# Gated two-way cross-attention with residual, then top-1 routed expert layer

A Trainium2 kernel in raw Bass, and a series of changes to it. Each change is traced through the code, then its result is given.

`attend` walks 8 batches of 512 rows: batch 0 and batch 7 stand outside the loop, and `Fori(1, B - 1)` covers batches 1 to 6. PE, ACT, DVE and Pool follow one step list. Within the run of batch b, steps with `rel` -1 finish batch b - 1 (`M`, `NT`, `LG`, `RK`) and steps with `rel` 1 prepare batch b + 1 (`XS`, `XD`, `CD`, `XT`, `CT`). SP moves rows, PE multiplies and transposes into PSUM banks, ACT and DVE read those banks, and Pool normalises rows and scatters token ids into `list_dram`. Inside a block, every order between engines, and between dependent instructions of DVE or Pool, rests on semaphores whose counts only grow, such as `x1_done`, `stats_stored`, `listed` and the chain counts behind `then`. `run_experts` then gathers the listed rows through a ring of 3 buffers and applies the expert that each tile belongs to.

## The inputs

The reference program's inputs, by name, type and shape:

~~~text
x: float32 [8, 512, 512]
ctx_1024: float32 [8, 512, 512]
g_xattn: float32 [1]
g_ffn: float32 [1]
L0_xattn_Wq_c: float32 [512, 512]
L0_xattn_bq_c: float32 [512]
L0_xattn_Wk_s: float32 [512, 512]
L0_xattn_bk_s: float32 [512]
L0_xattn_Wv_s: float32 [512, 512]
L0_xattn_bv_s: float32 [512]
L0_xattn_Wq_s: float32 [512, 512]
L0_xattn_bq_s: float32 [512]
L0_xattn_Wk_c: float32 [512, 512]
L0_xattn_bk_c: float32 [512]
L0_xattn_Wv_c: float32 [512, 512]
L0_xattn_bv_c: float32 [512]
L0_xattn_Wg: float32 [512, 1024]
L0_xattn_bg: float32 [512]
L0_ffn_router_w: float32 [512, 8]
L0_ffn_router_b: float32 [8]
L0_ffn_expert_w: float32 [8, 512, 512]
L0_ffn_expert_b: float32 [8, 512]
~~~

## The kernel

This version passes the check below. Parts that the changes do not touch are left out, as marked.

~~~python
from contextlib import ExitStack
import concourse.bass as bass
from concourse import mybir
from concourse.alu_op_type import AluOpType as ALU
F32 = mybir.dt.float32
F32R = mybir.dt.float32r
BF16 = mybir.dt.bfloat16
I32 = mybir.dt.int32
ACT = mybir.ActivationFunctionType
AX = mybir.AxisListType.X
P = 128
B, L, H, E = 8, 512, 512, 8
C = H // P
T = L // P
N = B * L
SCALE = float(H) ** -0.5
EPS = 1e-5
HI, LO = 0, 1
PASSES = ((HI, HI), (HI, LO), (LO, HI))
TILES = (N + E * (P - 1)) // P
SLOTS = E * N + TILES * P
ROWX = H + 4
A_X, A_C, CT, XT, WV_S, WV_C, WG_C, WG_S = range(8)
def f32(ap):
    return ap.bitcast(F32)
def gated_attention_and_experts(nc, x, ctx_in, g_xattn, g_ffn, Wq_c, bq_c, Wk_s, bk_s, Wv_s, bv_s,
# ... lines 27 to 31 left out
    x1_dram = nc.dram_tensor("x1_rows", (N + 1, ROWX), F32, kind="Internal").ap()
    list_dram = nc.dram_tensor("token_lists", (SLOTS, 1), I32, kind="Internal").ap()
    with ExitStack() as top:
        def sb(name, shape, dt=F32, stack=top):
            return stack.enter_context(nc.sbuf_tensor(name, shape, dt))
        def ps(name, shape, dt=F32, stack=top):
            return stack.enter_context(nc.psum_tensor(name, shape, dt))
        def sem(name):
            return top.enter_context(nc.semaphore(name))
# ... lines 41 to 61 left out
def product(pe, bank, lhsT, rhs, start=True, stop=True):
# ... lines 63 to 68 left out
    return last
def await_count(engine, carrier, semaphore, count):
    engine.wait_ge(semaphore, count)
    engine.sem_inc(carrier, 1)
def prepare_weights(nc, _sb, _ps, v):
    arena, ident, ones_bf, before_bf = v["arena"], v["ident"], v["ones_bf"], v["before_bf"]
# ... lines 75 to 79 left out
    with ExitStack() as scope:
        def sb(name, shape, dt=F32):
            return scope.enter_context(nc.sbuf_tensor(name, shape, dt))
        def sem(name):
            return scope.enter_context(nc.semaphore(name))
        RAW = 3
# ... lines 86 to 98 left out
        bank = [scope.enter_context(nc.psum_tensor(f"w_bank{i}", [P, 512], F32)) for i in range(4)]
        fold = [scope.enter_context(nc.psum_tensor(f"w_fold{i}", [P, 512], F32)) for i in range(2)]
# ... lines 101 to 115 left out
        def chunks(w):
            return w.rearrange("(c p) h -> p c h", p=P)
        matrices = [v["Wq_c"], v["Wk_s"], v["Wq_s"], v["Wk_c"], v["Wv_s"], v["Wv_c"],
                    Wg[:, 0:H], Wg[:, H:2 * H]]
        def raw_count(j):
            return raw_loaded[j % RAW], 16 * (j // RAW + 1)
        GROUPS = [("A", d, m) for d in range(2) for m in range(C)] + \
# ... lines 123 to 125 left out
            def _(sp):
                for j in range(8):
                    before = j - RAW
                    if 0 <= before < 4:
                        sp.wait_ge(fold_mm, before // 2 + 1)
                        sp.wait_ge(nat_lo, before + 1)
                    elif before >= 4:
                        sp.wait_ge(group_mm, 8 + C * (before - 3))
                    sp.dma_start(raw[:, j % RAW], chunks(matrices[j])).then_inc(raw_loaded[j % RAW], 16)
# ... lines 135 to 171 left out
            def _(pool):
                done = [0]
                def then(ins):
                    done[0] += 1
                    ins.then_inc(pool_chain, 1)
                    pool.wait_ge(pool_chain, done[0])
                then(pool.memset(ident[:], 0.0))
                pool.affine_select(out=ident[:], in_=ident[:], compare_op=ALU.not_equal, fill=1.0, base=0,
                                   pattern=[[-1, P]], channel_multiplier=1).then_inc(consts, 1)
                pool.memset(ones_f[:], 1.0).then_inc(consts, 1)
                pool.memset(fill_i[:], N).then_inc(filled, 1)
                pool.memset(zero_row[:], 0.0).then_inc(filled, 1)
                pool.memset(ones_bf[:], 1.0)
                pool.memset(eps_col[:], EPS)
                pool.memset(minus_half[:], -0.5)
                then(pool.memset(before_bf[:], 1.0))
                pool.affine_select(out=before_bf[:], in_=before_bf[:], compare_op=ALU.is_gt, fill=0.0, base=0,
                                   pattern=[[1, P]], channel_multiplier=-1)
                pool.iota(token_ids[:], pattern=[[P, T]], base=0, channel_multiplier=1)
                pool.iota(rank_i[:], pattern=[[0, T], [-1, E]], base=E, channel_multiplier=0)
                then(pool.iota(list_i[:], pattern=[[N, E]], base=0, channel_multiplier=0))
                pool.tensor_copy(rank_of_e[:], rank_i[:])
                pool.tensor_copy(list_start[:], list_i[:])
                pool.tensor_copy(list_end[:], list_i[:])
# ... lines 196 to 198 left out
                def then(ins):
                    links[0] += 1
                    ins.then_inc(w_chain, 1)
                    dve.wait_ge(w_chain, links[0])
# ... lines 203 to 263 left out
def steps_of_a_batch(first, last):
    def one(kind, rel, d, i):
        return [(kind, rel, d, i)]
    s = []
    s += one("Q", 0, 0, 0) + one("Q", 0, 0, 1) + one("Q", 0, 0, 2)
    prev = (lambda kind, i: one(kind, -1, 0, i)) if not first else (lambda kind, i: [])
    nxt = (lambda kind, i: one(kind, 1, 0, i)) if not last else (lambda kind, i: [])
    s += prev("M", 0) + prev("M", 1) + one("Q", 0, 0, 3) + one("V", 0, 0, 0)
    s += prev("M", 2) + prev("M", 3) + prev("NT", 0)
    for t in range(T):
        s += one("S", 0, 0, t) + prev("LG", t)
        if t < T - 1:
            s += prev("NT", t + 1)
    s += one("V", 0, 0, 1) + one("PT", 0, 0, 0) + one("PT", 0, 0, 1) + prev("RK", 0)
    s += one("U", 0, 0, 0) + one("PT", 0, 0, 2) + one("V", 0, 0, 2) + one("U", 0, 0, 1)
    s += one("PT", 0, 0, 3) + one("V", 0, 0, 3) + one("U", 0, 0, 2) + one("U", 0, 0, 3)
    s += one("Q", 0, 1, 0) + nxt("CD", 0) + one("Q", 0, 1, 1) + nxt("XS", 0) + one("Q", 0, 1, 2) + nxt("XS", 1)
    s += one("Q", 0, 1, 3) + nxt("XD", 0) + one("V", 0, 1, 0) + nxt("XD", 1) + nxt("CT", 0)
    s += one("S", 0, 1, 0) + one("S", 0, 1, 1) + nxt("CD", 1) + nxt("CT", 1)
    s += one("S", 0, 1, 2) + one("S", 0, 1, 3) + nxt("CD", 2) + nxt("CT", 2)
    s += one("V", 0, 1, 1) + one("PT", 0, 1, 0) + one("PT", 0, 1, 1) + one("U", 0, 1, 0) + nxt("CD", 3) + nxt("CT", 3)
    s += one("PT", 0, 1, 2) + one("V", 0, 1, 2) + one("U", 0, 1, 1)
    s += one("PT", 0, 1, 3) + one("V", 0, 1, 3) + one("U", 0, 1, 2) + nxt("XT", 0) + one("U", 0, 1, 3) + nxt("XT", 1)
    s += one("G", 0, 0, 0) + nxt("XS", 2) + one("G", 0, 0, 1) + nxt("XS", 3) + nxt("XD", 2) + nxt("XT", 2)
    s += one("G", 0, 0, 2) + nxt("XD", 3) + nxt("XT", 3) + one("G", 0, 0, 3)
    return s
def steps_before():
    s = []
    for t in range(T):
        s += [("XS", 0, 0, t), ("XD", 0, 0, t), ("CD", 0, 0, t), ("XT", 0, 0, t), ("CT", 0, 0, t)]
    return s
# ... lines 295 to 299 left out
def attend(nc, _sb, _ps, v):
# ... lines 301 to 306 left out
    with ExitStack() as scope:
        def sb(name, shape, dt=F32):
            return scope.enter_context(nc.sbuf_tensor(name, shape, dt))
        def ps(name):
            return scope.enter_context(nc.psum_tensor(name, [P, 512], F32))
        def sem(name):
            return scope.enter_context(nc.semaphore(name))
# ... lines 314 to 317 left out
        probs = sb("probs", [P, T, L])
        x_tile = sb("x_tile", [P, 2, H])
        c_tile = sb("c_tile", [P, H])
        x1_tile = sb("x1_tile", [P, 2, H])
# ... lines 322 to 324 left out
        junk = sb("junk", [P, H], BF16)
        bn_x = sb("bn_x", [P, 6])
        mv_x = sb("mv_x", [P, 2, 2])
        rstd_x = sb("rstd_x", [P, 2])
        bn_1 = sb("bn_1", [P, 6])
        stats = sb("stats", [P, T, 4])
        row_next = sb("row_next", [P, 2, T])
# ... lines 332 to 349 left out
        q_mm, v_mm, s_mm, u_mm, g_mm = sem("q_mm"), sem("v_mm"), sem("s_mm"), sem("u_mm"), sem("g_mm")
        pt_tr, ct_tr, xt_tr, m_tr, nt_tr = sem("pt_tr"), sem("ct_tr"), sem("xt_tr"), sem("m_tr"), sem("nt_tr")
        lg_mm, rk_mm = sem("lg_mm"), sem("rk_mm")
        q_hi, v_hi, u_hi, pt_hi, ct_hi, xt_hi = (sem(n) for n in ("q_hi", "v_hi", "u_hi", "pt_hi", "ct_hi", "xt_hi"))
        q_lo, v_lo, u_lo, pt_lo, ct_lo, xt_lo = (sem(n) for n in ("q_lo", "v_lo", "u_lo", "pt_lo", "ct_lo", "xt_lo"))
        neg_top_ready, exp_done, inv_ready, probs_ready = sem("neg_top_ready"), sem("exp_done"), sem("inv_ready"), sem("probs_ready")
        tanh_done, diff_ready, diff_used, mix_done = sem("tanh_done"), sem("diff_ready"), sem("diff_used"), sem("mix_done")
        nt_copied, x1_done, x1_stats, normed_ready = sem("nt_copied"), sem("x1_done"), sem("x1_stats"), sem("normed_ready")
        x_stats, x_normed, x_dotted, c_dotted = sem("x_stats"), sem("x_normed"), sem("x_dotted"), sem("c_dotted")
        shifted, l_exp_done, one_hot_ready, ranks_read, slots_ready, gate_ready = (
            sem(n) for n in ("shifted", "l_exp_done", "one_hot_ready", "ranks_read", "slots_ready", "gate_ready"))
        ids_ready, listed = sem("ids_ready"), sem("listed")
        x_loaded = [sem("x_loaded0"), sem("x_loaded1")]
        c_loaded = sem("c_loaded")
        res_loaded = [sem("res_loaded0"), sem("res_loaded1")]
        x1_stored = [sem("x1_stored0"), sem("x1_stored1")]
        stats_stored = sem("stats_stored")
        dve_chain, pool_chain = sem("dve_chain"), sem("pool_chain")
        waits_passed, waits_passed_dve = sem("waits_passed_by_pool"), sem("waits_passed_by_dve")
        def per_dir(b, d, i):
            return 8 * b + 4 * d + i + 1
        def per_batch(b, i):
            return 4 * b + i + 1
        def per_slot(b, t):
            return 2 * b + t // 2 + 1
        def tile(i):
            return slice(i * P, (i + 1) * P)
        def keys_of(d):
            return CT if d == 0 else XT
        def queries_of(d):
            return XT if d == 0 else CT
        IN_MM = ("Q", "V", "S", "G")
        IN_TR = ("PT", "CT", "XT", "M", "NT")
        class Banks:
            def __init__(self):
                self.n = {"mm": 0, "tr": 0}
# ... lines 386 to 408 left out
                pe.wait_ge(nt_copied, per_batch(b + rel, i))
        with nc.Block() as block:
            @block.sync
            def _(sp):
                def rows(b, t):
                    return bass.ds(b * L + t * P, P)
                def load_x(b, t, first=False):
                    if not first:
                        sp.wait_ge(xt_tr, per_batch(b, t) - 2)
                        sp.wait_ge(x_dotted, per_batch(b, t) - 2)
                    sp.dma_start(x_tile[:, t % 2], x_rows[rows(b, t), :]).then_inc(x_loaded[t % 2], 16)
                def load_c(b, t, first=False):
                    if not first:
                        sp.wait_ge(ct_tr, per_batch(b, t) - 1)
                        sp.wait_ge(c_dotted, per_batch(b, t) - 1)
                    sp.dma_start(c_tile[:], c_rows[rows(b, t), :]).then_inc(c_loaded, 16)
                def load_residual(b, t, first=False):
                    if not first:
                        sp.wait_ge(x1_stored[t % 2], 16 * (per_slot(b, t) - 1))
                        sp.wait_ge(normed_ready, per_batch(b, t) - 2)
                    sp.dma_start(x1_tile[:, t % 2], x_rows[rows(b, t), :]).then_inc(res_loaded[t % 2], 16)
                def store_x1(b, t):
                    sp.wait_ge(x1_done, per_batch(b, t))
                    sp.dma_start(x1_dram[rows(b, t), 0:H], x1_tile[:, t % 2]).then_inc(x1_stored[t % 2], 16)
                def store_stats(b):
                    sp.wait_ge(gate_ready, b + 1)
                    sp.wait_ge(normed_ready, 4 * b + 4)
                    sp.dma_start(x1_dram[bass.ds(b * L, L), H:ROWX].rearrange("(t p) s -> p t s", p=P),
                                 stats[:]).then_inc(stats_stored, 16)
                def end_batch(b):
                    store_x1(b, 0)
                    store_x1(b, 1)
                    load_residual(b, 2)
                    load_residual(b, 3)
                    store_x1(b, 2)
                    store_x1(b, 3)
                def load_next(b):
                    load_c(b, 0)
                    load_x(b, 0)
                    load_x(b, 1)
                def load_rest(b):
                    for t in (1, 2, 3):
                        load_c(b, t)
                    load_x(b, 2)
                    load_x(b, 3)
                sp.sem_inc(stats_stored, 16)
                load_x(0, 0, first=True)
                load_c(0, 0, first=True)
                load_x(0, 1, first=True)
                load_residual(0, 0, first=True)
                load_residual(0, 1, first=True)
                load_c(0, 1)
                load_x(0, 2)
                load_c(0, 2)
                load_x(0, 3)
                load_c(0, 3)
                load_next(1)
                load_rest(1)
                with sp.Fori(1, B - 1) as b:
                    end_batch(b - 1)
                    load_next(b + 1)
                    store_stats(b - 1)
                    load_residual(b, 0)
                    load_residual(b, 1)
                    load_rest(b + 1)
                end_batch(B - 2)
                store_stats(B - 2)
                load_residual(B - 1, 0)
                load_residual(B - 1, 1)
                end_batch(B - 1)
                store_stats(B - 1)
                for s in range(2):
                    sp.wait_ge(x1_stored[s], 16 * 2 * B)
                sp.wait_ge(stats_stored, 16 * B + 16)
            @block.tensor
            def _(pe):
                held = {"mm": [], "tr": []}
                def take(b, step, before_loop):
                    ring, banks = ("mm", mm_bank) if step[0] in IN_MM else ("tr", tr_bank)
                    groups = held[ring]
                    groups.append((before_loop, step))
                    if len(groups) > 2:
                        ago, prev = groups[-3]
                        wait_readers(pe, b - (before_loop - ago), prev)
                    return banks[(len(groups) - 1) % 2]
                turn = [0, 0]
                def transposes(bank, block_of):
                    for n in range(4):
                        last = pe.transpose(bank[:, tile(n)], block_of(n), ident[:])
                    return last
                def run(b, steps):
                    here = turn[0]
                    for step in steps:
                        kind, rel, d, i = step
                        bb = b + rel
                        if kind in IN_MM + IN_TR:
                            bank = take(b, step, here)
                        if kind == "Q":
                            if i == 0 and d == 0:
                                pe.wait_ge(xt_lo, 4 * b + 4)
                                pe.wait_ge(ct_lo, 4 * b + 4)
                            product(pe, bank[:], lambda a, c: arena[:, A_X + d, a, c, tile(i)],
                                    lambda p, c: arena[:, queries_of(d), p, c]).then_inc(q_mm, 1)
                        elif kind == "V":
                            product(pe, bank[:], lambda a, c: arena[:, keys_of(d), a, c, tile(i)],
                                    lambda p, c: arena[:, WV_S + d, p, c]).then_inc(v_mm, 1)
                        elif kind == "S":
                            if i == 0:
                                pe.wait_ge(q_lo, per_dir(b, d, 3))
                            product(pe, bank[:], lambda a, c: q_pair[:, a, c, tile(i)],
                                    lambda p, c: arena[:, keys_of(d), p, c]).then_inc(s_mm, 1)
                        elif kind == "PT":
                            if i == 0:
                                pe.wait_ge(probs_ready, per_dir(b, d, 3))
                            transposes(bank, lambda n: probs[:, n, tile(i)]).then_inc(pt_tr, 1)
                        elif kind == "U":
                            if i == 0:
                                if not (here == 0 and d == 0):
                                    pe.wait_ge(u_lo, 8 * b + 4 * d)
# ... lines 528 to 547 left out
                        elif kind == "XT":
                            pe.wait_ge(x_normed, per_batch(bb, i))
                            transposes(bank, lambda n: x_tile[:, i % 2, tile(n)]).then_inc(xt_tr, 1)
                        elif kind == "M":
                            if i == 0:
                                pe.wait_ge(mix_done, 4 * bb + 4)
                            transposes(bank, lambda n: probs[:, n, tile(i)]).then_inc(m_tr, 1)
                        elif kind == "NT":
                            pe.wait_ge(normed_ready, per_batch(bb, i))
                            transposes(bank, lambda n: normed[:, tile(n)]).then_inc(nt_tr, 1)
                        elif kind == "LG":
                            if i == 0:
# ... lines 560 to 585 left out
            def _(act):
                banks = Banks()
                def run(b, steps, first=False):
                    for kind, rel, d, i in steps:
# ... lines 590 to 623 left out
                        elif kind == "NT":
                            act.wait_ge(nt_tr, per_batch(bb, i))
                            act.activation(normed_t[:], bank[:].rearrange("p (c t) -> p c t", c=C),
                                           ACT.Copy).then_inc(nt_copied, 1)
# ... lines 628 to 637 left out
            def _(dve):
                banks = Banks()
                chain = {"base": 0, "n": 0}
                def then(ins):
                    chain["n"] += 1
                    ins.then_inc(dve_chain, 1)
                    dve.wait_ge(dve_chain, chain["base"] + chain["n"])
                def bn_ready(ins):
                    then(ins)
                    dve.sem_inc(waits_passed_dve, 1)
                def invert(b, d, i):
                    dve.wait_ge(exp_done, per_dir(b, d, i))
                    dve.reciprocal(p_inv[:, d, i:i + 1], p_sum[:, d, i:i + 1]).then_inc(inv_ready, 1)
# ... lines 651 to 654 left out
                def run(b, steps, main=True):
                    if main:
                        dve.wait_ge(x_dotted, 4 * b + 4)
                        dve.wait_ge(c_dotted, 4 * b + 4)
                        then(dve.tensor_copy(row_const[:], row_next[:]))
                    for kind, rel, d, i in steps:
                        bb = b + rel
                        if kind in IN_MM + IN_TR:
                            bank = banks.take(kind)
                        if kind == "Q":
                            dve.wait_ge(q_hi, per_dir(b, d, i))
                            low(q_pair[:, LO, i], bank[:], q_pair[:, HI, i], c_col[:, d, i:i + 1]).then_inc(q_lo, 1)
                        elif kind == "V":
                            if i == 1:
                                invert(b, d, 3)
                            dve.wait_ge(v_hi, per_dir(b, d, i))
                            low(v_pair[:, i % 2, LO], bank[:], v_pair[:, i % 2, HI]).then_inc(v_lo, 1)
                        elif kind == "S":
                            dve.wait_ge(s_mm, per_dir(b, d, i))
                            then(dve.reduce_max(mx[:, d, i:i + 1], bank[:], axis=AX))
                            then(dve.scalar_tensor_tensor(top_of_row[:, d, i:i + 1], mx[:, d, i:i + 1], SCALE,
                                                          row_const[:, d, i:i + 1], ALU.mult, ALU.add))
                            dve.tensor_tensor(neg_top[:, d, i:i + 1], row_const[:, d, i:i + 1],
                                              top_of_row[:, d, i:i + 1], ALU.subtract).then_inc(neg_top_ready, 1)
                            if i > 0:
                                invert(b, d, i - 1)
                        elif kind == "PT":
                            dve.wait_ge(pt_hi, per_dir(b, d, i))
                            low(pt_pair[:, i % 2, LO], bank[:], pt_pair[:, i % 2, HI]).then_inc(pt_lo, 1)
                        elif kind == "U" and i == T - 1:
                            to = c2s_pair if d == 0 else q_pair
                            for m in range(C):
                                dve.wait_ge(u_hi, per_dir(b, d, m))
                                low(to[:, LO, m], u_bank[m][:], to[:, HI, m], bv_col[:, d, m:m + 1]).then_inc(u_lo, 1)
                        elif kind == "G":
                            dve.wait_ge(tanh_done, per_batch(b, i))
                            dve.wait_ge(diff_ready, per_batch(b, i))
                            mix = probs[:, i]
                            ins = dve.scalar_tensor_tensor(mix, mix, 1.0, diff[:], ALU.add, ALU.mult)
                            ins.then_inc(diff_used, 1)
                            dve.wait_ge(diff_used, per_batch(b, i))
                            then(dve.scalar_tensor_tensor(mix, mix, 0.5, f32(q_pair[:, HI, i]), ALU.mult, ALU.add))
                            dve.tensor_tensor(mix, mix, f32(q_pair[:, LO, i]), ALU.add).then_inc(mix_done, 1)
                        elif kind in ("CT", "XT"):
                            hi, lo, to = (ct_hi, ct_lo, CT) if kind == "CT" else (xt_hi, xt_lo, XT)
                            dve.wait_ge(hi, per_batch(bb, i))
                            low(arena[:, to, LO, :, tile(i)], bank[:].rearrange("p (c t) -> p c t", c=C),
                                arena[:, to, HI, :, tile(i)]).then_inc(lo, 1)
                        elif kind == "XS":
                            dve.wait_ge(x_loaded[i % 2], 16 * per_slot(bb, i))
                            bn_ready(dve.bn_stats(bn_x[:], x_tile[:, i % 2]))
                            dve.bn_aggr(mv_x[:, i % 2], bn_x[:]).then_inc(x_stats, 1)
                            dve.wait_ge(x_stats, per_batch(bb, i))
                        elif kind == "XD":
                            dve.wait_ge(x_normed, per_batch(bb, i))
                            dve.tensor_tensor_reduce(out=junk[:], in0=x_tile[:, i % 2], in1=u_row[:, 0], scale=SCALE,
                                                     scalar=u_const[:, 0:1], op0=ALU.mult, op1=ALU.add,
                                                     accum_out=row_next[:, 0, i:i + 1]).then_inc(x_dotted, 1)
                            dve.wait_ge(x_dotted, per_batch(bb, i))
                        elif kind == "CD":
                            dve.wait_ge(c_loaded, 16 * per_batch(bb, i))
                            dve.tensor_tensor_reduce(out=junk[:], in0=c_tile[:], in1=u_row[:, 1], scale=SCALE,
                                                     scalar=u_const[:, 1:2], op0=ALU.mult, op1=ALU.add,
                                                     accum_out=row_next[:, 1, i:i + 1]).then_inc(c_dotted, 1)
                            dve.wait_ge(c_dotted, per_batch(bb, i))
                        elif kind == "M":
                            dve.wait_ge(res_loaded[i % 2], 16 * per_slot(bb, i))
                            dve.wait_ge(m_tr, per_batch(bb, i))
                            x1 = x1_tile[:, i % 2]
                            dve.scalar_tensor_tensor(x1, bank[:], tanh_g[:, 0:1], x1, ALU.mult, ALU.add).then_inc(x1_done, 1)
                            dve.wait_ge(x1_done, per_batch(bb, i))
                            if i == 0:
                                dve.wait_ge(stats_stored, 16 * bb + 16)
                            bn_ready(dve.bn_stats(bn_1[:], x1))
                            dve.bn_aggr(stats[:, i, 0:2], bn_1[:]).then_inc(x1_stats, 1)
                            dve.wait_ge(x1_stats, per_batch(bb, i))
                        elif kind == "LG" and i == T - 1:
                            dve.wait_ge(lg_mm, 4 * bb + 4)
                            then(dve.tensor_tensor(logit[:], u_bank[0][:, 0:T * E].rearrange("p (t e) -> p t e", t=T),
                                                   router_b4[:], ALU.add))
                            then(dve.reduce_max(l_max[:], logit[:], axis=AX))
                            dve.tensor_tensor(logit[:], logit[:], l_max[:].unsqueeze(2).to_broadcast([P, T, E]),
                                              ALU.subtract).then_inc(shifted, 1)
                            dve.wait_ge(shifted, bb + 1)
                            then(dve.scalar_tensor_tensor(l_pick[:], logit[:], 0.0, rank_of_e[:], ALU.is_ge, ALU.mult))
                            then(dve.reduce_max(l_best[:], l_pick[:], axis=AX))
                            dve.tensor_tensor(one_hot[:], l_pick[:], l_best[:].unsqueeze(2).to_broadcast([P, T, E]),
                                              ALU.is_equal).then_inc(one_hot_ready, 1)
                        elif kind == "RK":
                            dve.wait_ge(rk_mm, bb + 1)
                            then(dve.tensor_tensor(l_pick[:], u_bank[1][:, 0:T * E].rearrange("p (t e) -> p t e", t=T),
                                                   list_end[:].unsqueeze(1).to_broadcast([P, T, E]), ALU.add))
                            dve.tensor_tensor(list_end[:], list_end[:], u_bank[1][:, T * E:(T + 1) * E],
                                              ALU.add).then_inc(ranks_read, 1)
                            then(dve.tensor_tensor(l_pick[:], l_pick[:], one_hot[:], ALU.mult))
                            then(dve.reduce_sum(slot_f[:], l_pick[:], axis=AX))
                            dve.wait_ge(ids_ready, bb + 1)
                            dve.tensor_copy(slot_i[:], slot_f[:]).then_inc(slots_ready, 1)
                            dve.wait_ge(l_exp_done, bb + 1)
                            then(dve.reduce_sum(l_sum[:], l_exp[:], axis=AX))
                            then(dve.reciprocal(l_max[:], l_sum[:]))
                            dve.tensor_scalar(stats[:, :, 3], l_max[:], tanh_g[:, 1:2], None,
                                              ALU.mult).then_inc(gate_ready, 1)
                run(0, steps_before(), main=False)
                run(0, steps_of_a_batch(True, False))
                done = chain["n"]
                chain.update(n=0)
                with dve.Fori(1, B - 1) as b:
                    chain["base"] = (b - 1) * DVE_LINKS + done
                    run(b, steps_of_a_batch(False, False))
                assert chain["n"] == DVE_LINKS, chain["n"]
                chain.update(base=done + (B - 2) * DVE_LINKS, n=0)
                run(B - 1, steps_of_a_batch(False, True))
                run(B - 1, steps_after(), main=False)
            @block.gpsimd
            def _(pool):
                chain = {"base": 0, "n": 0}
                def then(ins):
                    chain["n"] += 1
                    ins.then_inc(pool_chain, 1)
                    await_count(pool, waits_passed, pool_chain, chain["base"] + chain["n"])
                def normalise(b, d, i):
                    await_count(pool, waits_passed, inv_ready, per_dir(b, d, i))
                    pool.tensor_scalar(probs[:, i], probs[:, i], p_inv[:, d, i:i + 1], None,
                                       ALU.mult).then_inc(probs_ready, 1)
                def layernorm(to, rows, mean, var, rstd):
                    then(pool.tensor_scalar(rstd, var, eps_col[:], None, ALU.add))
                    then(pool.tensor_tensor(rstd, rstd, minus_half[:], ALU.pow))
                    return pool.tensor_scalar(to, rows, mean, rstd, ALU.subtract, ALU.mult)
                def run(b, steps, first=False):
                    for kind, rel, d, i in steps:
                        bb = b + rel
                        if kind == "S" and i > 0:
                            normalise(b, d, i - 1)
                        elif kind == "V" and i == 1:
                            normalise(b, d, 3)
                        elif kind == "XS":
                            await_count(pool, waits_passed, x_stats, per_batch(bb, i))
                            s = i % 2
                            layernorm(x_tile[:, s], x_tile[:, s], mv_x[:, s, 0:1], mv_x[:, s, 1:2],
                                      rstd_x[:, s:s + 1]).then_inc(x_normed, 1)
                        elif kind == "M":
                            await_count(pool, waits_passed, x1_stats, per_batch(bb, i))
                            if i > 0:
                                await_count(pool, waits_passed, nt_tr, per_batch(bb, i) - 1)
                            layernorm(normed[:], x1_tile[:, i % 2], stats[:, i, 0:1], stats[:, i, 1:2],
                                      stats[:, i, 2:3]).then_inc(normed_ready, 1)
                        elif kind == "G":
                            if i == 0:
                                await_count(pool, waits_passed, u_lo, 8 * b + 8)
                            if not (first and i == 0):
                                await_count(pool, waits_passed, diff_used, per_batch(b, i) - 1)
                            then(pool.tensor_tensor(diff[:], f32(c2s_pair[:, HI, i]), f32(q_pair[:, HI, i]), ALU.subtract))
                            then(pool.tensor_tensor(diff[:], diff[:], f32(c2s_pair[:, LO, i]), ALU.add))
                            pool.tensor_tensor(diff[:], diff[:], f32(q_pair[:, LO, i]), ALU.subtract).then_inc(diff_ready, 1)
                        elif kind == "RK":
                            await_count(pool, waits_passed, slots_ready, bb + 1)
                            await_count(pool, waits_passed, ids_ready, bb + 1)
                            for t in range(T):
                                pool.indirect_dma_start(
                                    out=list_dram, out_offset=bass.IndirectOffsetOnAxis(ap=slot_i[:, t:t + 1], axis=0),
                                    in_=token_ids[:, t:t + 1], in_offset=None).then_inc(listed, 16)
                            await_count(pool, waits_passed, listed, 16 * T * (bb + 1))
                            pool.tensor_scalar(token_ids[:], token_ids[:], float(L), None, ALU.add).then_inc(ids_ready, 1)
                pool.sem_inc(ids_ready, 1)
                run(0, steps_before())
                run(0, steps_of_a_batch(True, False), first=True)
                done = chain["n"]
                chain.update(n=0)
                with pool.Fori(1, B - 1) as b:
                    chain["base"] = (b - 1) * POOL_LINKS + done
                    run(b, steps_of_a_batch(False, False))
                assert chain["n"] == POOL_LINKS, chain["n"]
                chain.update(base=done + (B - 2) * POOL_LINKS, n=0)
                run(B - 1, steps_of_a_batch(False, True))
                run(B - 1, steps_after())
                await_count(pool, waits_passed, listed, 16 * T * B)
DVE_LINKS = 38
POOL_LINKS = 24
def run_experts(nc, _sb, _ps, v):
    arena, ident, list_start, list_end = v["arena"], v["ident"], v["list_start"], v["list_end"]
    x1_dram, list_dram, out_rows = v["x1_dram"], v["list_dram"], v["out_rows"]
    expert_w, expert_b = v["expert_w"], v["expert_b"]
    RING = 3
    TURNS = TILES // RING
    assert TILES % RING == 0
    with ExitStack() as scope:
        def sb(name, shape, dt=F32):
            return scope.enter_context(nc.sbuf_tensor(name, shape, dt))
        def sem(name):
            return scope.enter_context(nc.semaphore(name))
        RAW = 2
        raw = sb("e_raw", [P, RAW, C, H])
        bias = sb("e_bias", [P, E, H])
        row = sb("e_row", [P, RING, ROWX])
        idx = sb("e_idx", [P, RING], I32)
        normed = sb("e_normed", [P, RING, H])
        n_pair = sb("e_pair", [P, RING, 2, C, P], F32R)
        y = sb("e_y", [P, RING, H])
        tile_no = sb("tile_no", [P, TILES, E])
        tile_i = sb("tile_i", [P, TILES, E], I32)
        passed = sb("passed", [P, TILES, E])
        passed_tiles = sb("passed_tiles", [P, TILES, E])
        tiles_f = sb("tiles_f", [P, E])
        tiles_i = sb("tiles_i", [P, E], I32)
        tiles_end = sb("tiles_end", [P, E])
        e_of_tile = sb("e_of_tile", [P, TILES])
        t_of_tile = sb("t_of_tile", [P, TILES])
        start_f = sb("start_f", [P, TILES])
        start_i = sb("start_i", [P, TILES], I32)
        expert_i = sb("expert_i", [P, TILES], I32)
        tr_bank = [scope.enter_context(nc.psum_tensor(f"e_tr{i}", [P, 512], F32)) for i in range(RING)]
        y_bank = [scope.enter_context(nc.psum_tensor(f"e_yb{i}", [P, 512], F32)) for i in range(RING)]
# ... lines 868 to 876 left out
        pool_s = sem("e_pool_chain")
        waits_passed = sem("e_waits_passed_by_pool")
        with nc.Block() as block:
            @block.sync
            def _(sp):
                for e in range(E):
                    if e >= RAW:
                        sp.wait_ge(w_lo, e - RAW + 1)
                    sp.dma_start(raw[:, e % RAW], expert_w[e].rearrange("(c p) d -> p c d", p=P)).then_inc(raw_loaded[e % RAW], 16)
                sp.wait_ge(starts_ready, 1)
                def load_indices(turn, r, later):
                    if later:
                        sp.wait_ge(row_stored[r], 16 * turn)
                    start = sp.value_load(start_i[0:1, bass.ds(turn * RING + r, 1)], min_val=0, max_val=SLOTS - P)
                    sp.dma_start(idx[:, r:r + 1], list_dram[bass.ds(start, P), :]).then_inc(idx_loaded[r], 16)
                for r in range(RING):
                    load_indices(0, r, False)
                with sp.Fori(1, TURNS) as turn:
                    for r in range(RING):
                        load_indices(turn, r, True)
            @block.gpsimd
            def _(pool):
                pool.dma_start(bias[:].rearrange("p e d -> p (e d)"),
                               expert_b.rearrange("e d -> (e d)").partition_broadcast(P)).then_inc(bias_loaded, 16)
                pool.iota(tile_i[:], pattern=[[1, TILES], [0, E]], base=0, channel_multiplier=0).then_inc(pool_s, 1)
                await_count(pool, waits_passed, pool_s, 1)
                pool.tensor_copy(tile_no[:], tile_i[:]).then_inc(tile_no_ready, 1)
                def gather(turn, r, later):
                    await_count(pool, waits_passed, idx_loaded[r], 16 * (turn + 1))
                    if later:
                        await_count(pool, waits_passed, e_out, RING * turn + r - RING + 1)
                    pool.indirect_dma_start(out=row[:, r], out_offset=None, in_=x1_dram,
                                            in_offset=bass.IndirectOffsetOnAxis(ap=idx[:, r:r + 1], axis=0)
                                            ).then_inc(row_loaded[r], 16)
                def scatter(turn, r):
                    await_count(pool, waits_passed, e_out, RING * turn + r + 1)
                    pool.indirect_dma_start(out=out_rows, out_offset=bass.IndirectOffsetOnAxis(ap=idx[:, r:r + 1], axis=0),
                                            in_=y[:, r], in_offset=None, bounds_check=N - 1,
# ... lines 915 to 926 left out
                for r in range(RING):
                    await_count(pool, waits_passed, row_stored[r], 16 * TURNS)
            @block.scalar
            def _(act):
                for e in range(E):
                    act.wait_ge(raw_loaded[e % RAW], 16 * (e // RAW + 1))
                    act.activation(arena[:, e, HI], raw[:, e % RAW], ACT.Copy).then_inc(w_hi, 1)
                def tile_hi(turn, r):
                    act.wait_ge(e_tr, RING * turn + r + 1)
                    act.activation(n_pair[:, r, HI], tr_bank[r][:].rearrange("p (c t) -> p c t", c=C),
                                   ACT.Copy).then_inc(e_hi, 1)
                with act.Fori(0, TURNS) as turn:
                    for r in range(RING):
                        tile_hi(turn, r)
# ... lines 941 to 943 left out
                def then(ins):
                    links[0] += 1
                    ins.then_inc(chain_s, 1)
                    dve.wait_ge(chain_s, links[0])
# ... lines 948 to 1012 left out
            def _(pe):
                def transpose_rows(turn, r, later):
                    n = RING * turn + r
                    pe.wait_ge(e_normed, n + 1)
                    for c in range(C):
                        last = pe.transpose(tr_bank[r][:, c * P:(c + 1) * P], normed[:, r, c * P:(c + 1) * P], ident[:])
                    last.then_inc(e_tr, 1)
                def expert(turn, r, later):
                    n = RING * turn + r
                    e = pe.value_load(expert_i[0:1, bass.ds(n, 1)], min_val=0, max_val=E - 1)
                    pe.wait_ge(e_lo, n + 1)
                    if later:
                        pe.wait_ge(e_bias, n - RING + 1)
                    product(pe, y_bank[r][:], lambda a, c: n_pair[:, r, a, c],
                            lambda b, c: arena[:, bass.ds(e, 1), b, c].rearrange("p o d -> p (o d)")).then_inc(e_mm, 1)
                pe.wait_ge(experts_ready, 1)
                transpose_rows(0, 0, False)
                pe.wait_ge(w_lo, E)
                for r in range(RING):
                    transpose_rows(*((0, r + 1) if r < RING - 1 else (1, 0)), False)
                    expert(0, r, False)
                with pe.Fori(1, TURNS - 1) as turn:
                    for r in range(RING):
                        nt, nr = (turn, r + 1) if r < RING - 1 else (turn + 1, 0)
                        transpose_rows(nt, nr, True)
                        expert(turn, r, True)
                for r in range(RING):
                    if r < RING - 1:
                        transpose_rows(TURNS - 1, r + 1, True)
                    expert(TURNS - 1, r, True)
_INS = ["x", "ctx_1024", "g_xattn", "g_ffn", "L0_xattn_Wq_c", "L0_xattn_bq_c", "L0_xattn_Wk_s", "L0_xattn_bk_s",
# ... lines 1044 to 1046 left out
def kernel(**inputs):
# ... lines 1048 to 1053 left out
    for name in _INS:
        a = _np.ascontiguousarray(inputs[name])
        arrays[f"in_{name}"] = a
        args.append(nc.dram_tensor(f"in_{name}", a.shape, _mybir.dt.from_np(a.dtype), kind="ExternalInput").ap())
    args.append(nc.dram_tensor("out", (B, L, H), _mybir.dt.float32, kind="ExternalOutput").ap())
# ... lines 1059 to 1062 left out
~~~

## The check

Each version is built for the chip and then run in the instruction-level simulator with its race detector on. The run must end, and the outputs must be finite and agree with the reference within bounds. A version can fail by a data race (a PSUM bank conflict among them), a semaphore race, a deadlock, NaN or inf, wrong values, a read of memory that it has not written, or a refusal by the build. The simulator fills memory that was never written with NaN and refuses most reads of bytes that still belong to an earlier tile.

## Change 1, to the kernel above

~~~diff
--- before.py
+++ after.py
@@ -451,7 +451,6 @@
                         load_c(b, t)
                     load_x(b, 2)
                     load_x(b, 3)
-                sp.sem_inc(stats_stored, 16)
                 load_x(0, 0, first=True)
                 load_c(0, 0, first=True)
                 load_x(0, 1, first=True)
@@ -479,7 +478,7 @@
                 store_stats(B - 1)
                 for s in range(2):
                     sp.wait_ge(x1_stored[s], 16 * 2 * B)
-                sp.wait_ge(stats_stored, 16 * B + 16)
+                sp.wait_ge(stats_stored, 16 * B)
             @block.tensor
             def _(pe):
                 held = {"mm": [], "tr": []}
@@ -748,7 +747,7 @@
                                               ALU.add).then_inc(ranks_read, 1)
                             then(dve.tensor_tensor(l_pick[:], l_pick[:], one_hot[:], ALU.mult))
                             then(dve.reduce_sum(slot_f[:], l_pick[:], axis=AX))
-                            dve.wait_ge(ids_ready, bb + 1)
+                            dve.wait_ge(listed, 16 * T * bb)
                             dve.tensor_copy(slot_i[:], slot_f[:]).then_inc(slots_ready, 1)
                             dve.wait_ge(l_exp_done, bb + 1)
                             then(dve.reduce_sum(l_sum[:], l_exp[:], axis=AX))
@@ -795,8 +794,7 @@
                                       rstd_x[:, s:s + 1]).then_inc(x_normed, 1)
                         elif kind == "M":
                             await_count(pool, waits_passed, x1_stats, per_batch(bb, i))
-                            if i > 0:
-                                await_count(pool, waits_passed, nt_tr, per_batch(bb, i) - 1)
+                            await_count(pool, waits_passed, nt_tr, per_batch(bb, i) - 1)
                             layernorm(normed[:], x1_tile[:, i % 2], stats[:, i, 0:1], stats[:, i, 1:2],
                                       stats[:, i, 2:3]).then_inc(normed_ready, 1)
                         elif kind == "G":
@@ -809,14 +807,13 @@
                             pool.tensor_tensor(diff[:], diff[:], f32(q_pair[:, LO, i]), ALU.subtract).then_inc(diff_ready, 1)
                         elif kind == "RK":
                             await_count(pool, waits_passed, slots_ready, bb + 1)
-                            await_count(pool, waits_passed, ids_ready, bb + 1)
+                            await_count(pool, waits_passed, ids_ready, bb)
                             for t in range(T):
                                 pool.indirect_dma_start(
                                     out=list_dram, out_offset=bass.IndirectOffsetOnAxis(ap=slot_i[:, t:t + 1], axis=0),
                                     in_=token_ids[:, t:t + 1], in_offset=None).then_inc(listed, 16)
                             await_count(pool, waits_passed, listed, 16 * T * (bb + 1))
                             pool.tensor_scalar(token_ids[:], token_ids[:], float(L), None, ALU.add).then_inc(ids_ready, 1)
-                pool.sem_inc(ids_ready, 1)
                 run(0, steps_before())
                 run(0, steps_of_a_batch(True, False), first=True)
                 done = chain["n"]
~~~

The change drops the opening increments of `stats_stored` and `ids_ready`, lowers SP's final count and Pool's `ids_ready` count, has DVE await `listed` before writing `slot_i`, and makes Pool's `nt_tr` wait unconditional. Two things are to be checked: whether every `stats_stored` count that DVE awaits in `M` can be reached, and whether `slot_i` is rewritten only after the previous scatters have read it.

`M` steps carry `rel` -1, so DVE meets its first one in the first trip of `Fori(1, B - 1)`, with `bb` 0. Its `scalar_tensor_tensor` takes `x1_done` to 1, and then `dve.wait_ge(stats_stored, 16 * bb + 16)` asks for 16. With the opening increment gone, the printed lines raise `stats_stored` only in `store_stats`.

SP calls `store_stats(b - 1)` after `end_batch(b - 1)`, whose second store awaits `x1_done` 2. That count belongs to `M` 1, behind DVE's wait. `store_stats(0)` would further need `gate_ready` 1 from DVE's `RK`. Pool sits at `x1_stats` 1, also behind the wait, so `normed_ready` and then `nt_tr` stay at 0. DVE waits for SP and SP for DVE.

For `slot_i`, a batch issues 4 scatters of 16 each, and those of batch `bb` need `slots_ready` at `bb + 1`, raised by the copy itself. At DVE's wait at most 4 * `bb` scatters can have been issued, so 64 * `bb` means all have ended. That place holds; the count in `M` can never be reached.

Verdict: it deadlocks.

Result: the version deadlocked.

~~~text
DeadlockException: Deadlock detected!
simulate(): machine quiescent with 26 timeline(s) still parked — deadlock:
  core 0 I-1536: parked on DeviceAcquire { device: Engine { engine: PE, component: WAIT_STAGE }, role: OTHER, parts: DeviceParts { mask: 65535, mode: 0 } }
  core 0 I-1536: parked on SemWait { wait: SyncWait { sync_type: semaphore, id: 150, ant_name: Some("x1_done"), wait_mode: sem_ge_reg, wait_value: None, wait_reg: Some("PE_tmp_1533") }, receive_overhead_ns: 29 }
  core 0 I-1537: parked on DeviceAcquire { device: Engine { engine: PE, component: WAIT_STAGE }, role: OTHER, parts: DeviceParts { mask: 65535, mode: 0 } }
  core 0 I-1538: parked on DeviceAcquire { device: Engine { engine: PE, component: WAIT_STAGE }, role: OTHER, parts: DeviceParts { mask: 65535, mode: 0 } }
[cut]
~~~

## Change 2, to the kernel above

~~~diff
--- before.py
+++ after.py
@@ -451,7 +451,6 @@
                         load_c(b, t)
                     load_x(b, 2)
                     load_x(b, 3)
-                sp.sem_inc(stats_stored, 16)
                 load_x(0, 0, first=True)
                 load_c(0, 0, first=True)
                 load_x(0, 1, first=True)
@@ -479,7 +478,7 @@
                 store_stats(B - 1)
                 for s in range(2):
                     sp.wait_ge(x1_stored[s], 16 * 2 * B)
-                sp.wait_ge(stats_stored, 16 * B + 16)
+                sp.wait_ge(stats_stored, 16 * B)
             @block.tensor
             def _(pe):
                 held = {"mm": [], "tr": []}
@@ -702,21 +701,18 @@
                                 arena[:, to, HI, :, tile(i)]).then_inc(lo, 1)
                         elif kind == "XS":
                             dve.wait_ge(x_loaded[i % 2], 16 * per_slot(bb, i))
-                            bn_ready(dve.bn_stats(bn_x[:], x_tile[:, i % 2]))
+                            then(dve.bn_stats(bn_x[:], x_tile[:, i % 2]))
                             dve.bn_aggr(mv_x[:, i % 2], bn_x[:]).then_inc(x_stats, 1)
-                            dve.wait_ge(x_stats, per_batch(bb, i))
                         elif kind == "XD":
                             dve.wait_ge(x_normed, per_batch(bb, i))
                             dve.tensor_tensor_reduce(out=junk[:], in0=x_tile[:, i % 2], in1=u_row[:, 0], scale=SCALE,
                                                      scalar=u_const[:, 0:1], op0=ALU.mult, op1=ALU.add,
                                                      accum_out=row_next[:, 0, i:i + 1]).then_inc(x_dotted, 1)
-                            dve.wait_ge(x_dotted, per_batch(bb, i))
                         elif kind == "CD":
                             dve.wait_ge(c_loaded, 16 * per_batch(bb, i))
                             dve.tensor_tensor_reduce(out=junk[:], in0=c_tile[:], in1=u_row[:, 1], scale=SCALE,
                                                      scalar=u_const[:, 1:2], op0=ALU.mult, op1=ALU.add,
                                                      accum_out=row_next[:, 1, i:i + 1]).then_inc(c_dotted, 1)
-                            dve.wait_ge(c_dotted, per_batch(bb, i))
                         elif kind == "M":
                             dve.wait_ge(res_loaded[i % 2], 16 * per_slot(bb, i))
                             dve.wait_ge(m_tr, per_batch(bb, i))
@@ -724,7 +720,7 @@
                             dve.scalar_tensor_tensor(x1, bank[:], tanh_g[:, 0:1], x1, ALU.mult, ALU.add).then_inc(x1_done, 1)
                             dve.wait_ge(x1_done, per_batch(bb, i))
                             if i == 0:
-                                dve.wait_ge(stats_stored, 16 * bb + 16)
+                                dve.wait_ge(stats_stored, 16 * bb)
                             bn_ready(dve.bn_stats(bn_1[:], x1))
                             dve.bn_aggr(stats[:, i, 0:2], bn_1[:]).then_inc(x1_stats, 1)
                             dve.wait_ge(x1_stats, per_batch(bb, i))
@@ -748,7 +744,7 @@
                                               ALU.add).then_inc(ranks_read, 1)
                             then(dve.tensor_tensor(l_pick[:], l_pick[:], one_hot[:], ALU.mult))
                             then(dve.reduce_sum(slot_f[:], l_pick[:], axis=AX))
-                            dve.wait_ge(ids_ready, bb + 1)
+                            dve.wait_ge(listed, 16 * T * bb)
                             dve.tensor_copy(slot_i[:], slot_f[:]).then_inc(slots_ready, 1)
                             dve.wait_ge(l_exp_done, bb + 1)
                             then(dve.reduce_sum(l_sum[:], l_exp[:], axis=AX))
@@ -795,8 +791,7 @@
                                       rstd_x[:, s:s + 1]).then_inc(x_normed, 1)
                         elif kind == "M":
                             await_count(pool, waits_passed, x1_stats, per_batch(bb, i))
-                            if i > 0:
-                                await_count(pool, waits_passed, nt_tr, per_batch(bb, i) - 1)
+                            await_count(pool, waits_passed, nt_tr, per_batch(bb, i) - 1)
                             layernorm(normed[:], x1_tile[:, i % 2], stats[:, i, 0:1], stats[:, i, 1:2],
                                       stats[:, i, 2:3]).then_inc(normed_ready, 1)
                         elif kind == "G":
@@ -809,14 +804,13 @@
                             pool.tensor_tensor(diff[:], diff[:], f32(q_pair[:, LO, i]), ALU.subtract).then_inc(diff_ready, 1)
                         elif kind == "RK":
                             await_count(pool, waits_passed, slots_ready, bb + 1)
-                            await_count(pool, waits_passed, ids_ready, bb + 1)
+                            await_count(pool, waits_passed, ids_ready, bb)
                             for t in range(T):
                                 pool.indirect_dma_start(
                                     out=list_dram, out_offset=bass.IndirectOffsetOnAxis(ap=slot_i[:, t:t + 1], axis=0),
                                     in_=token_ids[:, t:t + 1], in_offset=None).then_inc(listed, 16)
                             await_count(pool, waits_passed, listed, 16 * T * (bb + 1))
                             pool.tensor_scalar(token_ids[:], token_ids[:], float(L), None, ALU.add).then_inc(ids_ready, 1)
-                pool.sem_inc(ids_ready, 1)
                 run(0, steps_before())
                 run(0, steps_of_a_batch(True, False), first=True)
                 done = chain["n"]
~~~

The change replaces the seeded `stats_stored` and `ids_ready` counts, awaits `listed` before `slot_i`, makes the `nt_tr` wait unconditional, uses `then` for `bn_ready` in `XS`, and removes DVE's waits on its own `x_stats`, `x_dotted` and `c_dotted` in `XS`, `XD` and `CD`. Two things are to be checked: whether `bn_aggr` in `XS` reads `bn_x` after `bn_stats` wrote it, and whether each reuse of `bn_x` and `junk` is ordered.

In `XS`, `then` raises `dve_chain` on `bn_stats` and waits for `chain["base"] + chain["n"]` before `bn_aggr` is issued. `bn_ready` did the same and only added a `waits_passed_dve` increment, so the link count stays 38. `bn_aggr` reads a finished `bn_x`.

`steps_before` runs `XS`, `XD`, `CD` for t = 0. `XD` writes all of `junk` and raises `x_dotted`. `CD` then waits only for `c_loaded` 16, which SP's `load_c(0, 0, first=True)` supplies without awaiting DVE, and writes the same `junk`. DVE next awaits `x_dotted` at the start of the main `run`. The Trainium skill's page "VectorE: DVE Perf Modes" says the flush between ops is no data-visibility fence, so the two writes are unordered: a data race. No printed line reads `junk`, so no printed result depends on which write lands last.

`bn_x` is a second fault: the batch list puts only a `Q` between `XS` 0 and `XS` 1. It comes later, since in `steps_before` each `XD` awaits `x_normed`, which Pool raises after `x_stats`.

Verdict: it fails with a data race.

Result: the version failed with a data race.

~~~text
RaceCondition: Single-core race (core 0)
WRITE(junk) without proper synchronization with prior op WRITE(junk) which is DVE instruction #43, but this WRITE is only synchronized with DVE instructions through #42.
Prior Instruction I-3349 : DVE TENSOR_TENSOR_REDUCE wait:S[x_normed]>=1 out=[dt.bfloat16@junk_set:[[512, 128], [1, 512]], dt.float32@row_next_set:[[8, 128], [1, 1]]] in=[dt.float32@x_tile_set:[[1024, 128], [1, 512]], dt.float32@u_row_set:[[1024, 128], [1, 512]], dt.float32@u_const_set:[[2, 128], [1, 1]], 0.04419417382415922] isa_opcode=174 verify=True op_name=TENSOR_TENSOR_REDUCE rd1_en=True subdim=0 shape=CustomDveShape.TTSS imm2=0.0 row=1 perf_max=0 stateful=False 
[cut]
~~~

## Change 3, to the kernel above

~~~diff
--- before.py
+++ after.py
@@ -451,7 +451,6 @@
                         load_c(b, t)
                     load_x(b, 2)
                     load_x(b, 3)
-                sp.sem_inc(stats_stored, 16)
                 load_x(0, 0, first=True)
                 load_c(0, 0, first=True)
                 load_x(0, 1, first=True)
@@ -479,7 +478,7 @@
                 store_stats(B - 1)
                 for s in range(2):
                     sp.wait_ge(x1_stored[s], 16 * 2 * B)
-                sp.wait_ge(stats_stored, 16 * B + 16)
+                sp.wait_ge(stats_stored, 16 * B)
             @block.tensor
             def _(pe):
                 held = {"mm": [], "tr": []}
@@ -704,7 +703,6 @@
                             dve.wait_ge(x_loaded[i % 2], 16 * per_slot(bb, i))
                             bn_ready(dve.bn_stats(bn_x[:], x_tile[:, i % 2]))
                             dve.bn_aggr(mv_x[:, i % 2], bn_x[:]).then_inc(x_stats, 1)
-                            dve.wait_ge(x_stats, per_batch(bb, i))
                         elif kind == "XD":
                             dve.wait_ge(x_normed, per_batch(bb, i))
                             dve.tensor_tensor_reduce(out=junk[:], in0=x_tile[:, i % 2], in1=u_row[:, 0], scale=SCALE,
@@ -724,10 +722,9 @@
                             dve.scalar_tensor_tensor(x1, bank[:], tanh_g[:, 0:1], x1, ALU.mult, ALU.add).then_inc(x1_done, 1)
                             dve.wait_ge(x1_done, per_batch(bb, i))
                             if i == 0:
-                                dve.wait_ge(stats_stored, 16 * bb + 16)
+                                dve.wait_ge(stats_stored, 16 * bb)
                             bn_ready(dve.bn_stats(bn_1[:], x1))
                             dve.bn_aggr(stats[:, i, 0:2], bn_1[:]).then_inc(x1_stats, 1)
-                            dve.wait_ge(x1_stats, per_batch(bb, i))
                         elif kind == "LG" and i == T - 1:
                             dve.wait_ge(lg_mm, 4 * bb + 4)
                             then(dve.tensor_tensor(logit[:], u_bank[0][:, 0:T * E].rearrange("p (t e) -> p t e", t=T),
@@ -748,7 +745,7 @@
                                               ALU.add).then_inc(ranks_read, 1)
                             then(dve.tensor_tensor(l_pick[:], l_pick[:], one_hot[:], ALU.mult))
                             then(dve.reduce_sum(slot_f[:], l_pick[:], axis=AX))
-                            dve.wait_ge(ids_ready, bb + 1)
+                            dve.wait_ge(listed, 16 * T * bb)
                             dve.tensor_copy(slot_i[:], slot_f[:]).then_inc(slots_ready, 1)
                             dve.wait_ge(l_exp_done, bb + 1)
                             then(dve.reduce_sum(l_sum[:], l_exp[:], axis=AX))
@@ -795,8 +792,7 @@
                                       rstd_x[:, s:s + 1]).then_inc(x_normed, 1)
                         elif kind == "M":
                             await_count(pool, waits_passed, x1_stats, per_batch(bb, i))
-                            if i > 0:
-                                await_count(pool, waits_passed, nt_tr, per_batch(bb, i) - 1)
+                            await_count(pool, waits_passed, nt_tr, per_batch(bb, i) - 1)
                             layernorm(normed[:], x1_tile[:, i % 2], stats[:, i, 0:1], stats[:, i, 1:2],
                                       stats[:, i, 2:3]).then_inc(normed_ready, 1)
                         elif kind == "G":
@@ -809,14 +805,13 @@
                             pool.tensor_tensor(diff[:], diff[:], f32(q_pair[:, LO, i]), ALU.subtract).then_inc(diff_ready, 1)
                         elif kind == "RK":
                             await_count(pool, waits_passed, slots_ready, bb + 1)
-                            await_count(pool, waits_passed, ids_ready, bb + 1)
+                            await_count(pool, waits_passed, ids_ready, bb)
                             for t in range(T):
                                 pool.indirect_dma_start(
                                     out=list_dram, out_offset=bass.IndirectOffsetOnAxis(ap=slot_i[:, t:t + 1], axis=0),
                                     in_=token_ids[:, t:t + 1], in_offset=None).then_inc(listed, 16)
                             await_count(pool, waits_passed, listed, 16 * T * (bb + 1))
                             pool.tensor_scalar(token_ids[:], token_ids[:], float(L), None, ALU.add).then_inc(ids_ready, 1)
-                pool.sem_inc(ids_ready, 1)
                 run(0, steps_before())
                 run(0, steps_of_a_batch(True, False), first=True)
                 done = chain["n"]
~~~

The change replaces the seeded `stats_stored` and `ids_ready` counts, awaits `listed` before `slot_i`, makes the `nt_tr` wait unconditional, and removes DVE's waits on its own `x_stats` and `x1_stats`. Two things are to be checked: whether `bn_x` is rewritten in `XS` only after the earlier `bn_aggr` has read it, and whether the same order holds for `bn_1` in `M`.

`bn_x` is one buffer of 6 columns. In `run(0, ...)` the list holds `nxt("XS", 0) + one("Q", 0, 1, 2) + nxt("XS", 1)`. `XS` 0 of batch 1 ends with `bn_aggr` reading `bn_x` and raising `x_stats` to 5. `Q` then awaits `q_hi` 7 and writes `q_pair`. `XS` 1 awaits `x_loaded[1]` at 48 and issues `bn_stats`, which writes `bn_x`.

Neither wait depends on that `bn_aggr`. The load behind 48 is `load_x(1, 1)`, which awaits `xt_tr` and `x_dotted` at 4, both events of batch 0. For `Q` 2 PE's `take` looks back to `groups[-3]`, `Q` 0, a step before `XS` 0. DVE awaits `x_normed` 5, which follows `x_stats` 5, only in `XD` 0, after `XS` 1. The rewrite is unordered against the read: a data race on `bn_x`.

For `bn_1`, every `M` awaits its own `x1_done` before `bn_stats`. That instruction lies behind the previous `bn_aggr` in VectorE's strict FIFO queue, so `bn_1` holds. Its steps begin only in the next batch's run anyway.

Verdict: it fails with a data race.

Result: the version failed with a data race.

~~~text
RaceCondition: Single-core race (core 0)
WRITE(bn_x) without proper synchronization with prior op READ(bn_x) which is DVE instruction #111, but this WRITE is only synchronized with DVE instructions through #110.
Prior Instruction I-3483 : DVE BNStatsAggregate out=[dt.float32@mv_x_set:[[4, 128], [1, 2]]] in=[dt.float32@bn_x_set:[[6, 128], [1, 6]]]  update:S[x_stats]++1
Current Instruction I-3487 : DVE BNStats wait:S[x_loaded1]>=48 out=[dt.float32@bn_x_set:[[6, 128], [1, 6]]] in=[dt.float32@x_tile_set+512:[[1024, 128], [1, 512]]]  update:S[dve_chain]++1
~~~

## Change 4, to the kernel above

~~~diff
--- before.py
+++ after.py
@@ -748,7 +748,7 @@
                                               ALU.add).then_inc(ranks_read, 1)
                             then(dve.tensor_tensor(l_pick[:], l_pick[:], one_hot[:], ALU.mult))
                             then(dve.reduce_sum(slot_f[:], l_pick[:], axis=AX))
-                            dve.wait_ge(ids_ready, bb + 1)
+                            dve.wait_ge(listed, 16 * T * bb)
                             dve.tensor_copy(slot_i[:], slot_f[:]).then_inc(slots_ready, 1)
                             dve.wait_ge(l_exp_done, bb + 1)
                             then(dve.reduce_sum(l_sum[:], l_exp[:], axis=AX))
@@ -795,8 +795,7 @@
                                       rstd_x[:, s:s + 1]).then_inc(x_normed, 1)
                         elif kind == "M":
                             await_count(pool, waits_passed, x1_stats, per_batch(bb, i))
-                            if i > 0:
-                                await_count(pool, waits_passed, nt_tr, per_batch(bb, i) - 1)
+                            await_count(pool, waits_passed, nt_tr, per_batch(bb, i) - 1)
                             layernorm(normed[:], x1_tile[:, i % 2], stats[:, i, 0:1], stats[:, i, 1:2],
                                       stats[:, i, 2:3]).then_inc(normed_ready, 1)
                         elif kind == "G":
~~~

The change makes DVE await `listed` instead of `ids_ready` before it writes `slot_i`, and makes Pool await `nt_tr` before every `layernorm` into `normed`, the first of a batch included. Two things are to be checked: whether `listed` at `16 * T * bb` means that all earlier scatters have finished reading `slot_i`, and whether the `nt_tr` count awaited at `i == 0` is always reached.

Each `RK` issues T = 4 scatters that read `slot_i`, and each adds 16 to `listed`, 64 a batch. Pool issues those of batch `bb` after `slots_ready` reaches `bb + 1`, and that count is raised by DVE's `tensor_copy` into `slot_i`, behind its wait. So at DVE's wait at most 4 * `bb` scatters can have been issued, and 64 * `bb` is their full sum. The Trainium skill's page "DMA: Bandwidth & Descriptors" says only the full 16 means a transfer's data has landed. No later scatter can fill the count early, so every earlier read of `slot_i` is over. Batch 0 asks for 0.

At `i == 0` Pool awaits `nt_tr` at `per_batch(bb, 0) - 1`, which is 4 * `bb`. Batch 0 again asks for 0. For a later batch the count is the four `NT` steps of batch `bb - 1`, which PE runs one batch before its first `NT` of `bb`. They await `normed_ready` up to 4 * `bb`, raised by Pool's earlier `layernorm` calls, and nothing from the one now waiting. The count is reached, and `normed` is rewritten only after its last transpose.

Verdict: it passes the check.

Result: the version passed the check.
